# A change to a kernel

A Trainium2 kernel in raw Bass. Each change is traced through the code before it is run; then its result is given, and at the end why.

## The inputs

The reference program's inputs, by name, type and shape:

~~~text
x: float32 [8, 112, 256]
ctx_768: float32 [8, 375, 192]
g_xattn: float32 [1]
g_ffn: float32 [1]
L0_xattn_Wq: float32 [256, 256]
L0_xattn_bq: float32 [256]
L0_xattn_Wk: float32 [192, 256]
L0_xattn_bk: float32 [256]
L0_xattn_Wv: float32 [192, 256]
L0_xattn_bv: float32 [256]
L0_xattn_Wo: float32 [256, 256]
L0_xattn_bo: float32 [256]
L0_ffn_wg: float32 [256, 8]
L0_ffn_W: float32 [8, 256, 256]
L0_ffn_b: float32 [8, 256]
~~~

## The kernel

This version passes the check below. Parts that the changes do not touch are left out, as marked.

~~~python
from contextlib import ExitStack
import numpy as np
import concourse.bass as bass
from concourse import mybir
F32 = mybir.dt.float32
BF16 = mybir.dt.bfloat16
I32 = mybir.dt.int32
ALU = mybir.AluOpType
ACT = mybir.ActivationFunctionType
AX = mybir.AxisListType
B, NQ, D = 8, 112, 256
NK, DC = 375, 192
H, HD = 16, 16
E, CAP = 8, 112
# ... lines 15 to 18 left out
NCH = 3
CK = NK // NCH
G = H // 4
UNITS = G * NCH
HALF = UNITS // 2
KQ = NK + NQ
APART = 8
K_PART = (0, 0, 0, 1, 1, 2)
Q_PART = (0, 1, 2, 0, 1, 0)
NPROD = len(K_PART)
MAXROW = 128 - 2
LAID = 16 * 2 * NPROD
TWO_ONES = float(np.array([0x3F803F80], np.uint32).view(np.float32)[0])
FAR = 4096
# ... lines 33 to 41 stand in the diff
    with ExitStack() as stack:
        def sb(name, shape, dt=F32):
            return stack.enter_context(nc.sbuf_tensor(name, shape, dt))
        def ps(name, shape):
            return stack.enter_context(nc.psum_tensor(name, shape, F32))
# ... lines 47 to 53 stand in the diff
        bo_sb = sb("bo_sb", [NQ, D])
        tbo = sb("tbo", [NQ, D])
        wg_sb = sb("wg_sb", [128, 2, E])
        wT_sb = sb("wT_sb", [128, E, 2, D])
        be_sb = sb("be_sb", [NQ, E, D])
        gate_sb = sb("gate_sb", [NQ, 2])
# ... lines 60 to 66 stand in the diff
        expert_no = sb("expert_no", [NQ, B, E])
        x_sb = sb("x_sb", [NQ, B, D])
        rows = sb("rows", [NQ, B, ROW])
        ctx_sb = sb("ctx_sb", [128, RING, 2, NK])
# ... lines 71 to 77 left out
        parts_q = sb("parts_q", [128, 2, 3, 2, NQ], BF16)
        rest_k = sb("rest_k", [128, 2, NK])
        rest_q = sb("rest_q", [128, 2, NQ])
        k6_flat = sb("k6", [128, RING, H * NK], BF16)
        k6 = k6_flat[:, :, :].rearrange("p r (h n) -> p r h n", n=NK)
        q6_flat = sb("q6", [128, RING, H * NQ], BF16)
        q6 = q6_flat[:, :, :].rearrange("p r (h n) -> p r h n", n=NQ)
        v_sb = sb("v_sb", [128, RING, NCH, H, 32])
# ... lines 86 to 91 stand in the diff
        onT = sb("onT", [128, NQ * 2])
        onorm = sb("onorm", [128, 2, NQ])
# ... lines 94 to 104 left out
        slot = sb("slot", [NQ, B], I32)
        kept = sb("kept", [NQ, 1])
# ... lines 107 to 112 stand in the diff
        sc = [ps(f"sc{i}", [128, 512]) for i in range(2)]
        st = [ps(f"sT{i}", [128, 512]) for i in range(2)]
        pj = ps("pj", [128, 2, 512])
# ... lines 116 to 118 left out
        s_x12 = sem("x_1_2_loaded")
        s_xrest = sem("x_rest_loaded")
        s_gate = sem("gates_loaded")
        s_tanh = sem("tanh_ready")
        s_wk = sem("wk_loaded")
        s_wq = sem("wq_loaded")
        s_wv = sem("wv_loaded")
        s_wo = sem("wo_loaded")
        s_bo = sem("bo_loaded")
        s_tbo = sem("bo_times_tanh_ready")
        s_xbo = sem("bo_added_to_x")
# ... lines 130 to 135 stand in the diff
        s_stat = sem("variance_ready")
        s_rstd = sem("rstd_ready")
        s_xn = sem("xn_ready")
        s_xnT = sem("xnT_in_psum")
        s_xnTe = sem("xnT_ready")
        s_kq = sem("kq_in_psum")
        s_hi = sem("kq_hi_ready")
        s_rest = sem("kq_rest_ready")
        s_mid = sem("kq_mid_ready")
        s_lo = sem("kq_lo_ready")
        s_laid = [sem(f"kq_rows_laid_{r}") for r in range(RING)]
        s_v = sem("v_in_psum")
        s_ve = sem("v_ready")
        s_sc = sem("scores_in_psum")
        s_max = sem("max_taken")
        s_mhi = sem("max_hi_ready")
        s_mp = sem("max_parts_ready")
        s_mT = sem("max_parts_in_psum")
        s_mrows = sem("max_rows_ready")
        s_mrow = sem("max_rows_laid")
# ... lines 156 to 161 left out
        s_x1 = sem("x1_ready")
# ... lines 163 to 165 left out
        s_outx = sem("x1_in_out")
        s_wg = sem("wg_loaded")
# ... lines 168 to 173 left out
        s_tri = sem("triangle_ready")
        s_eno = sem("expert_numbers_ready")
# ... lines 176 to 179 left out
        s_slot = sem("slots_ready")
        s_empty = sem("empty_rows_ready")
        s_token = sem("token_numbers_ready")
# ... lines 183 to 216 left out
        XN_TURNS = (((0, 1), st[0]), ((1, 3), misc), ((3, 5), st[0]), ((5, 7), st[1]), ((7, 8), misc))
# ... lines 218 to 224 left out
        def _(sp):
# ... lines 226 to 229 left out
            def lay_keys(b, part):
                for j in range(NPROD):
                    if K_PART[j] == part:
                        sp.dma_start(k6[j:128:APART, b % RING, :, :], parts_k[:, b % 2, part, :, :])\
                          .then_inc(s_laid[b % RING], 16)
            def lay_queries(b, part):
                for j in range(NPROD):
                    if Q_PART[j] == part:
                        sp.dma_start(q6[j:128:APART, b % RING, :, :], parts_q[:, b % 2, part, :, :])\
                          .then_inc(s_laid[b % RING], 16)
            def lay(b):
                for part, ready in enumerate((s_hi, s_mid, s_lo)):
                    sp.wait_ge(ready, 2 * b + 1)
                    lay_keys(b, part)
                    sp.wait_ge(ready, 2 * b + 2)
                    lay_queries(b, part)
            def load_expert(e):
# ... lines 247 to 261 stand in the diff
                    sp.wait_ge(s_pad, 5)
                    lay(2)
# ... lines 264 to 270 stand in the diff
                    sp.wait_ge(s_st, UNITS * t)
                    lay(t + 2)
# ... lines 273 to 275 left out
                if t == 5:
                    sp.wait_ge(s_empty, 1)
                    sp.dma_start(slots.rearrange("(e c) d -> c e d", e=E), xin[:, :, :])\
                      .then_inc(s_cleared, 16)
                    sp.dma_start(be_sb[:, :, :], be.partition_broadcast(NQ)).then_inc(s_be, 16)
# ... lines 281 to 291 stand in the diff
            for e in range(E):
                sp.dma_start(xin[:, e, X1:ROW], slots[e * CAP:(e + 1) * CAP, X1:ROW])\
                  .then_inc(s_xinx[e], 16)
            sp.wait_ge(s_last, 1)
            sp.dma_start(out[B - 1, :, :], last[:, :]).then_inc(s_lastout, 16)
            sp.wait_ge(s_lastout, 16)
        @block.tensor
        def _(pe):
            def turn_xn(n):
                (lo, hi), bank = XN_TURNS[n]
                pe.wait_ge(s_xn, hi)
                for b in range(lo, hi):
                    for c in range(2):
                        at = (2 * (b - lo) + c) * NQ
                        mm = pe.transpose(bank[:, at:at + NQ], xn[:, b, c * 128:(c + 1) * 128],
                                          ident[0:NQ, 0:NQ])
                mm.then_inc(s_xnT, 1)
            def project_k(b, m):
                if m == 0:
                    pe.wait_ge(s_ctx[b % RING], 16 * (b // RING + 1))
                    if b >= 1:
                        pe.wait_ge(s_rest, 2 * b)
                        pe.wait_ge(s_ve, 2 * (b - 1))
                for c in range(2):
                    mm = pe.matmul(pj[:, m, 0:NK], wk_sb[:, c, m * 128:(m + 1) * 128],
                                   ctx_sb[:, b % RING, c, :], start=(c == 0), stop=(c == 1))
                if b == 0 and m == 1:
                    mm.then_inc(s_kq, 1)
            def project_q(b, m):
                cols = slice(m * 128, (m + 1) * 128)
# ... lines 322 to 328 stand in the diff
                at = v_psum01(b)[:, n, :, :] if n < 2 else v_psum2(b)
                for c in range(2):
                    mm = pe.matmul(at.rearrange("p h d -> p (h d)"),
                                   ctx_sb[:, b % RING, c, n * CK:(n + 1) * CK], wv_sb[:, c, :],
                                   start=(c == 0), stop=(c == 1))
                if n >= 1:
                    mm.then_inc(s_v, 1)
            def scores(b, h):
                if h == 0:
                    pe.wait_ge(s_laid[b % RING], LAID * (b // RING + 1))
                if 16 * b + h >= 2:
                    pe.wait_ge(s_max, 16 * b + h - 1)
                if h == 0 and b > 0:
                    pe.wait_ge(s_mrows, b)
                pe.matmul(sc[h % 2][0:NQ, 0:NK], q6[0:MAXROW, b % RING, h, :], k6[0:MAXROW, b % RING, h, :],
                          start=True, stop=True).then_inc(s_sc, 1)
            def turn_max(b):
# ... lines 346 to 355 stand in the diff
                    h = 4 * g + j
                    mm = pe.matmul(st[n % 2][0:CK, j * NQ:(j + 1) * NQ],
                                   k6[:, b % RING, h, c * CK:(c + 1) * CK], q6[:, b % RING, h, :],
                                   start=True, stop=True)
                mm.then_inc(s_st, 1)
            def probs_v(b, n):
                g, c = divmod(n, NCH)
                pe.wait_ge(s_p, UNITS * b + n + 1)
                if n == 0:
                    pe.wait_ge(s_ve, 2 * b + 2)
# ... lines 366 to 369 left out
                for j in range(4):
                    mm = pe.matmul(pv[32 * j:32 * j + 32, g * NQ:(g + 1) * NQ],
# ... lines 372 to 376 left out
            def half_of_probs_v(b, part):
                for n in range(part * HALF, (part + 1) * HALF):
                    probs_v(b, n)
            def through_wo(b):
                pe.wait_ge(s_on, b + 1)
                for g in range(2):
                    mm = pe.matmul(misc[0:NQ, 0:D], onorm[:, g, :], wo_sb[:, g, :],
                                   start=(g == 0), stop=(g == 1))
                mm.then_inc(s_op, 1)
            def turn_xn2(b):
                pe.wait_ge(s_xn2, b + 1)
                for c in range(2):
                    mm = pe.transpose(misc[:, c * NQ:(c + 1) * NQ],
                                      rows[:, b, c * 128:(c + 1) * 128], ident[0:NQ, 0:NQ])
                mm.then_inc(s_x2T, 1)
            def logits(b):
                pe.wait_ge(s_x2Te, b + 1)
                for c in range(2):
                    mm = pe.matmul(logits_at(b, b + 1), x2T[:, b, c, :], wg_sb[:, c, :],
                                   start=(c == 0), stop=(c == 1))
                mm.then_inc(s_lg, 1)
            def places(n):
                lo, hi = ROUTED[n]
                pe.wait_ge(s_mask, n + 1)
                at = places_at(lo, hi)
                for b in range(hi - 1):
                    own_from = max(lo, b + 1)
                    pe.matmul(at[:, (own_from - lo) * E:], every[:, :],
                              maskb[:, b:b + 1, :].to_broadcast([NQ, hi - own_from, E]),
# ... lines 406 to 417 stand in the diff
            project_q(0, 1)
# ... lines 419 to 455 stand in the diff
                            pe.wait_ge(s_ve, 2 * t + 2)
# ... lines 457 to 501 stand in the diff
                    mm = pe.transpose(sc[e % 2][:, c * CAP:(c + 1) * CAP],
                                      xin[:, e, c * 128:(c + 1) * 128], ident[0:CAP, 0:CAP])
                mm.then_inc(s_xinT, 1)
            def product(e):
                pe.wait_ge(s_xinTe, e + 1)
                if e >= 2:
                    pe.wait_ge(s_res, e - 1)
                for c in range(2):
                    mm = pe.matmul(pj[0:CAP, e % 2, 0:D], xinT[e][:, c, :], wT_sb[:, e, c, :],
                                   start=(c == 0), stop=(c == 1))
                mm.then_inc(s_y, 1)
            def dense(n):
                for c in range(2):
                    mm = pe.matmul(dense_banks[n][0:NQ, :], x2T[:, B - 1, c, :],
                                   wT_sb[:, 2 * n:2 * n + 2, c, :], start=(c == 0), stop=(c == 1))
# ... lines 517 to 559 stand in the diff
                (lo, hi), bank = XN_TURNS[n]
                act.wait_ge(s_xnT, n + 1)
                leave(xnT[:, lo:hi, :, :].rearrange("p b c n -> p (b c n)"),
                      bank[:, 0:2 * (hi - lo) * NQ], s_xnTe)
            def leave_hi_k(b):
                act.wait_ge(s_kq, k_done(b))
                if b >= 2:
                    act.wait_ge(s_laid[(b - 2) % RING], LAID * ((b - 2) // RING + 1))
# ... lines 568 to 585 left out
            def probs(b, n):
                act.wait_ge(s_st, UNITS * b + n + 1)
                if b >= 1:
                    act.wait_ge(s_pv, 2 * (b - 1) + n // HALF + 1)
                nc.scalar.activation(prob[0:CK, n, :], st[n % 2][0:CK, 0:4 * NQ], ACT.Exp,
                                     scale=SCALE).then_inc(s_p, 1)
            def leave_max_rows(b):
                act.wait_ge(s_mT, b + 1)
# ... lines 594 to 599 stand in the diff
            def router_exp(n):
                lo, hi = ROUTED[n]
                act.wait_ge(s_shift, n + 1)
                nc.scalar.activation(expd[:, lo:hi, :], shifted[:, lo:hi, :], ACT.Exp).then_inc(s_exp, 1)
            leave_xnT(0)
# ... lines 605 to 665 stand in the diff
            def link(ins):
                chained[0] += 1
                ins.then_inc(s_chain, 1)
                dve.wait_ge(s_chain, chained[0])
# ... lines 670 to 676 left out
            def normalise(n, lo, hi):
                dve.wait_ge(s_rstd, n + 1)
                for b in range(lo, hi):
                    nc.vector.scalar_tensor_tensor(xn[:, b, :], x_sb[:, b, :], mv1[:, b, 0:1],
                                                   rs1[:, b:b + 1].to_broadcast([NQ, D]),
                                                   ALU.subtract, ALU.mult).then_inc(s_xn, 1)
# ... lines 683 to 688 left out
            def rest_of_q(b):
                dve.wait_ge(s_hi, 2 * b + 2)
                nc.vector.tensor_tensor(rest_q[:, :, :], q_psum(b), parts_q[:, b % 2, 0, :, :],
                                        ALU.subtract).then_inc(s_rest, 1)
            def take_max(b, h):
                dve.wait_ge(s_sc, 16 * b + h + 1)
                nc.vector.tensor_reduce(nmax[:, h:h + 1], sc[h % 2][0:NQ, 0:NK], axis=AX.X, op=ALU.max,
                                        negate=True).then_inc(s_max, 1)
            def split_max(b):
                dve.wait_ge(s_max, 16 * (b + 1))
                if b >= 1:
                    dve.wait_ge(s_mT, b)
                nc.vector.tensor_copy(mparts[:, 0, :], nmax[:, :]).then_inc(s_mhi, 1)
# ... lines 702 to 707 stand in the diff
                turned = pvT[:, :].rearrange("p (k i) -> p k i", i=32)
# ... lines 709 to 718 left out
            def add_x(b):
                dve.wait_ge(s_op, b + 1)
                nc.vector.scalar_tensor_tensor(rows[:, b, X1:X1 + D], misc[0:NQ, 0:D], tanh_sb[:, 0:1],
                                               x_sb[:, b, :], ALU.mult, ALU.add).then_inc(s_x1, 1)
                dve.wait_ge(s_x1, b + 1)
                link(nc.vector.bn_stats(st2[:, b, :], rows[:, b, X1:X1 + D]))
                nc.vector.bn_aggr(mv2[:, b, :], st2[:, b, :]).then_inc(s_stat2, 1)
            def normalise_2(b):
# ... lines 727 to 733 stand in the diff
                dve.wait_ge(s_lg, hi)
                link(nc.vector.tensor_reduce(lmax[:, lo:hi], lg, axis=AX.X, op=ALU.max))
                top = lmax[:, lo:hi].unsqueeze(2).to_broadcast(each)
                nc.vector.tensor_tensor(shifted[:, lo:hi, :], lg, top, ALU.subtract).then_inc(s_shift, 1)
                link(nc.vector.tensor_tensor(hit[:, lo:hi, :], lg, top, ALU.is_equal))
                link(nc.vector.scalar_tensor_tensor(cand[:, lo:hi, :], hit[:, lo:hi, :], -float(E),
                                                    expert_no[:, lo:hi, :], ALU.mult, ALU.add))
                link(nc.vector.tensor_reduce(idx[:, lo:hi], cand[:, lo:hi, :], axis=AX.X, op=ALU.min))
# ... lines 742 to 747 stand in the diff
                link(nc.vector.tensor_scalar(rows[:, lo:hi, GATE], esum[:, lo:hi], tanh_sb[:, 1:2], None,
# ... lines 749 to 755 left out
            def assign(n):
                lo, hi = ROUTED[n]
                nc.vector.tensor_scalar(first[:, lo:hi], idx[:, lo:hi], float(E), float(CAP),
                                        ALU.add, ALU.mult)
                find_places(n)
                nc.vector.tensor_scalar(lost[:, lo:hi], place[:, lo:hi], float(CAP), float(FAR),
                                        ALU.is_ge, ALU.mult)
                link(nc.vector.tensor_tensor(slotf[:, lo:hi], first[:, lo:hi], place[:, lo:hi], ALU.add))
                nc.vector.tensor_tensor(slot[:, lo:hi], slotf[:, lo:hi], lost[:, lo:hi], ALU.add)\
                    .then_inc(s_slot, 1)
            def weigh_last():
                b = B - 1
                find_places(2)
                link(nc.vector.scalar_tensor_tensor(kept[:, :], place[:, b:b + 1], float(CAP),
                                                    rows[:, b, GATE:GATE + 1], ALU.is_lt, ALU.mult))
# ... lines 771 to 777 stand in the diff
            dve.wait_ge(s_x, 16)
            statistics(0, 1)
            normalise(0, 0, 1)
            rest_of_k(0)
# ... lines 782 to 797 stand in the diff
                    if t == 0 and n == 7:
                        dve.wait_ge(s_tanh, 1)
# ... lines 800 to 827 stand in the diff
                dve.wait_ge(s_xinx[e], 16)
                nc.vector.scalar_tensor_tensor(yb[:, e, :], be_sb[:, e, :], xin[:, e, GATE:GATE + 1],
                                               xin[:, e, X1:X1 + D], ALU.mult, ALU.add).then_inc(s_yb, 1)
            def result(e):
                dve.wait_ge(s_yb, e + 1)
                dve.wait_ge(s_y, e + 1)
# ... lines 834 to 847 stand in the diff
            dve.wait_ge(s_bias, 1)
            link(nc.vector.tensor_tensor(last[:, :], misc[0:NQ, 0:D], rows[:, B - 1, X1:X1 + D], ALU.add))
            for e in range(E):
                dve.wait_ge(s_dense, e // 2 + 1)
                ins = nc.vector.scalar_tensor_tensor(
# ... lines 853 to 858 left out
        def _(pool):
            chained = [0]
            def link(ins):
                chained[0] += 1
                ins.then_inc(s_pchain, 1)
                pool.wait_ge(s_pchain, chained[0])
# ... lines 865 to 867 left out
            def first_rstd(n, lo, hi):
                pool.wait_ge(s_stat, n + 1)
                rstd(ve1, mv1, rs1, lo, hi).then_inc(s_rstd, 1)
# ... lines 871 to 878 left out
            def normalise_2(b):
                pool.wait_ge(s_stat2, b + 1)
                link(rstd(ve2, mv2, rs2, b, b + 1))
                nc.gpsimd.tensor_scalar(rows[:, b, 0:D], rows[:, b, X1:X1 + D], mv2[:, b, 0:1],
                                        rs2[:, b:b + 1], ALU.subtract, ALU.mult).then_inc(s_xn2, 1)
# ... lines 884 to 888 left out
            link(nc.gpsimd.memset(ident[:, :], 0.0))
            nc.gpsimd.affine_select(out=ident[:, :], in_=ident[:, :], compare_op=ALU.not_equal,
# ... lines 891 to 914 stand in the diff
                if t == 0:
# ... lines 916 to 920 left out
                if t == 1:
# ... lines 922 to 931 left out
                    nc.gpsimd.iota(expert_no[:, :, :], pattern=[[0, B], [1, E]], base=0,
                                   channel_multiplier=0, allow_small_or_imprecise_dtypes=True)\
                        .then_inc(s_eno, 1)
                if t == 7:
                    pool.wait_ge(s_cleared, 16)
                    pool.wait_ge(s_slot, 1)
# ... lines 938 to 940 left out
            pool.wait_ge(s_slot, 2)
# ... lines 942 to 948 stand in the diff
                    out_rows, bass.IndirectOffsetOnAxis(
# ... lines 950 to 987 left out
~~~

## The check

Each version is built for the chip and then run in the instruction-level simulator with its race detector on. The run must end, and the outputs must be finite and agree with the reference within bounds. A version can fail by a data race, a semaphore race, a deadlock, NaN or inf, wrong values, a read of memory that it has not written, or a refusal by the build. The simulator fills memory that was never written with NaN and refuses most reads of bytes that still belong to an earlier tile. The race detector takes semaphore waits and drains, with what follows from them, as order. Queue order serves between TensorE's matmuls and transposes, except in the row-tile case below; on another engine it does not order a compute instruction's write after an earlier compute instruction's read, whatever the distance. It also counts as data races, when nothing orders them, two engines on one PSUM bank and 32-partition quadrant, reads included; two matmuls from different row tiles of one tiling mode into one bank and quadrant; and two Pool instructions in which different Q7 cores both read or both write the same 16 partitions, the cores being counted from each operand's start partition. A wait on an engine's compute instruction covers its earlier compute instructions. Most reads of SBUF or PSUM bytes last written under another tensor's name are refused, padding included.

## Change 1, to the kernel above

~~~diff
--- before.py
+++ after.py
@@ -33,9 +33,18 @@
 RING = 3
 ROW = 2 * D + 2
 GATE, TOKEN, X1 = D, D + 1, D + 2
-HEADS = ((0, 1), (2, 3), (), (4, 5), (6,), (7, 8), (9, 10), (11,), (12, 13), (14, 15), (), ())
-ROUTED = ((0, 5), (5, 7), (7, 8))
+HEADS = ((0, 1), (2, 3), (4,), (5, 6), (7,), (8, 9), (10, 11), (12,), (13, 14), (15,), (), ())
+LATE_HEADS = ((0, 1), (2, 3), (4, 5), (6, 7), (8, 9), (10,), (11, 12), (13,), (14, 15), (), (), ())
+UNIT = tuple((n,) for n in range(UNITS))
+TWO_UNITS = tuple((2 * n, 2 * n + 1) if n < HALF else () for n in range(UNITS))
+LAST = B - 1
+FIRST_OF_LAST = ((), (), (), (), (), (), (), (0,), (1,), (2, 3), (4,), (5,))
+ROUTED = ((0, 6), (6, 7), (7, 8))
 SENT = B - 1
+def heads_in(t, n):
+    return (HEADS if t + 2 < B else LATE_HEADS)[n]
+def units_in(t, n):
+    return (UNIT if t + 2 < B else TWO_UNITS)[n]
 def build(nc, x, ctxT, gx, gf, wq, bq, wk, wv, wo, bo, wg, wT, be, out):
     slots = nc.dram_tensor("slots", (SLOTS, ROW), F32).ap()
     out_rows = out.rearrange("b n d -> (b n) d")
@@ -47,7 +56,8 @@
         def sem(name):
             return stack.enter_context(nc.semaphore(name))
         wq_sb = sb("wq_sb", [128, 2, D])
-        bq_sb = sb("bq_sb", [1, D])
+        bq_rows = sb("bq_rows", [128, D], BF16)
+        ones_b = sb("ones_b", [128, NQ], BF16)
         wk_sb = sb("wk_sb", [128, 2, D])
         wv_sb = sb("wv_sb", [128, 2, D])
         wo_sb = sb("wo_sb", [128, 2, D])
@@ -60,7 +70,6 @@
         tanh_sb = sb("tanh_sb", [NQ, 2])
         ident = sb("ident", [128, 128])
         ident_b = sb("ident_b", [NQ, NQ], BF16)
-        ones_row = sb("ones_row", [1, NQ])
         half = sb("half", [NQ, B])
         before = sb("before", [NQ, NQ], BF16)
         every = sb("every", [NQ, NQ], BF16)
@@ -86,6 +95,7 @@
         nmax = sb("nmax", [NQ, H])
         mparts = sb("mparts", [NQ, 2, H], BF16)
         mrows = sb("mrows", [2 * H, NQ], BF16)
+        last_mrows = sb("last_mrows", [H, 2, NQ], BF16)
         prob = sb("prob", [128, UNITS, 4 * NQ])
         pvT = sb("pvT", [128, NQ * G])
         rden = sb("rden", [128, NQ * G // 32])
@@ -107,6 +117,9 @@
         mix = sb("mix", [NQ, E])
         mixT = sb("mixT", [E, NQ])
         xin = sb("xin", [CAP, E, ROW])
+        bq_sb, bq_rest = prob[0:3, 0, 0:D], prob[0:3, 1, 0:D]
+        bq_part = prob[0:3, 2, 0:D].bitcast(BF16).rearrange("p (j n) -> p j n", j=2)
+        ones_row = prob[0:1, 3, 0:NQ]
         x2T, yb, res, own, last, be8 = xnT, xn, x_sb, hit, bo_sb, tbo[0:E, :]
         st2, mv2, ve2, rs2, slotf = st1, mv1, ve1, rs1, first
         xinT = [xnT[:, e, :, :] for e in range(E - 1)] + [xnT[:, B, :, :]]
@@ -130,6 +143,8 @@
         s_ident = sem("identity_ready")
         s_cones = sem("ones_below_ctx_ready")
         s_dconst = sem("vector_constants_ready")
+        s_bq = sem("query_bias_parts_ready")
+        s_bqz = sem("query_bias_rows_cleared")
         s_pad = sem("spare_rows_ready")
         s_vones = sem("v_ones_ready")
         s_ctx = [sem(f"ctx_{r}_loaded") for r in range(RING)]
@@ -247,15 +262,22 @@
                 sp.dma_start(wT_sb[:, e, :, :], wT[e].rearrange("c p f -> p c f")).then_inc(s_wT, 16)
             sp.dma_start(wk_sb[:, :, :], wk.rearrange("c p n -> p c n")).then_inc(s_wk, 16)
             load_ctx(0)
-            sp.dma_start(x_sb[:, 1:3, :], x.rearrange("b p d -> p b d")[:, 1:3, :]).then_inc(s_x12, 16)
             sp.dma_start(wv_sb[:, :, :], wv.rearrange("c p n -> p c n")).then_inc(s_wv, 16)
             load_ctx(1)
+            sp.dma_start(x_sb[:, 1:3, :], x.rearrange("b p d -> p b d")[:, 1:3, :]).then_inc(s_x12, 16)
             sp.dma_start(x_sb[:, 3:B, :], x.rearrange("b p d -> p b d")[:, 3:B, :]).then_inc(s_xrest, 16)
             sp.wait_ge(s_pad, 2)
-            lay(0)
+            for part, ready in enumerate((s_hi, s_mid, s_lo)):
+                sp.wait_ge(ready, 1)
+                lay_keys(0, part)
             load_ctx(2)
+            for n, g in enumerate((gx, gf)):
+                sp.dma_start(gate_sb[:, n:n + 1], g.partition_broadcast(NQ)).then_inc(s_gate, 16)
+            sp.dma_start(bo_sb[:, :], bo.partition_broadcast(NQ)).then_inc(s_bo, 16)
             sp.wait_ge(s_pad, 4)
             lay(1)
+            sp.dma_start(wo_sb[:, :, :], wo).then_inc(s_wo, 16)
+            sp.dma_start(wg_sb[:, :, :], wg.rearrange("c p e -> p c e")).then_inc(s_wg, 16)
             out_v = out.rearrange("b n d -> n b d")
             for t in range(B + 1):
                 if t == 0:
@@ -264,7 +286,7 @@
                 if t + 3 < B:
                     sp.wait_ge(s_v, 2 * t + 2)
                     load_ctx(t + 3)
-                if t < B:
+                if t < LAST:
                     sp.wait_ge(s_mrows, t + 1)
                     sp.dma_start(q6[MAXROW:128, t % RING, :, :], mrows[:, :]).then_inc(s_mrow, 16)
                 if 1 <= t and t + 2 < B:
@@ -281,11 +303,14 @@
                     sp.wait_ge(s_xbo, 1)
                     sp.dma_start(be8, be).then_inc(s_be8, 16)
                 if t == 6:
-                    sp.wait_ge(s_x1, 5)
-                    sp.dma_start(out_v[:, 0:5, :], rows[:, 0:5, X1:X1 + D]).then_inc(s_outx, 16)
-            for b in (5, 6):
-                sp.wait_ge(s_x1, b + 1)
-                sp.dma_start(out_v[:, b, :], rows[:, b, X1:X1 + D]).then_inc(s_outx, 16)
+                    sp.wait_ge(s_x1, 6)
+                    sp.dma_start(out_v[:, 0:6, :], rows[:, 0:6, X1:X1 + D]).then_inc(s_outx, 16)
+            for part in range(2):
+                sp.wait_ge(s_mrows, LAST + part + 1)
+                sp.dma_start(q6[MAXROW:128, LAST % RING, part * 8:part * 8 + 8, :], last_mrows[:, part, :])\
+                  .then_inc(s_mrow, 16)
+            sp.wait_ge(s_x1, 7)
+            sp.dma_start(out_v[:, 6, :], rows[:, 6, X1:X1 + D]).then_inc(s_outx, 16)
             sp.wait_ge(s_scat, 16 * SENT)
             for e in range(E):
                 sp.dma_start(xin[:, e, 0:X1], slots[e * CAP:(e + 1) * CAP, 0:X1]).then_inc(s_xin[e], 16)
@@ -322,7 +347,10 @@
                 at = q_psum(b)[:, m, :]
                 for c in range(2):
                     pe.matmul(at, wq_sb[:, c, cols], xnT[:, b, c, :], start=(c == 0), stop=False)
-                mm = pe.matmul(at, bq_sb[:, cols], ones_row[:, :], start=False, stop=True)
+                if b == 0:
+                    mm = pe.matmul(at, bq_sb[0:1, cols], ones_row, start=False, stop=True)
+                else:
+                    mm = pe.matmul(at, bq_rows[:, cols], ones_b[:, :], start=False, stop=True)
                 if m == 1:
                     mm.then_inc(s_kq, 1)
             def project_v(b, n):
@@ -346,10 +374,18 @@
                 pe.wait_ge(s_mp, b + 1)
                 pe.matmul(sc[0][0:2 * H, 0:NQ], mparts[:, :, :].rearrange("p j h -> p (j h)"),
                           ident_b[:, :], start=True, stop=True).then_inc(s_mT, 1)
+            def turn_last_max(part):
+                pe.wait_ge(s_mp, LAST + part + 1)
+                if part == 0:
+                    pe.wait_ge(s_ve, 2 * B)
+                pe.matmul(pj[0:H, part, 0:NQ], mparts[:, :, part * 8:part * 8 + 8],
+                          ident_b[:, :], start=True, stop=True).then_inc(s_mT, 1)
             def scores_T(b, n):
                 g, c = divmod(n, NCH)
                 if n == 0:
                     pe.wait_ge(s_mrow, 16 * (b + 1))
+                if b == LAST and n == HALF:
+                    pe.wait_ge(s_mrow, 16 * (b + 2))
                 if UNITS * b + n >= 2:
                     pe.wait_ge(s_p, UNITS * b + n - 1)
                 for j in range(4):
@@ -406,12 +442,12 @@
                               start=(b == 0), stop=False, skip_group_check=True)
                 pe.matmul(at, before[:, :], maskb[:, lo:hi, :], start=False, stop=True,
                           skip_group_check=True).then_inc(s_place, 1)
-            pe.wait_ge(s_ident, 1)
-            turn_xn(0)
             pe.wait_ge(s_wk, 16)
             pe.wait_ge(s_dconst, 1)
             project_k(0, 0)
             project_k(0, 1)
+            pe.wait_ge(s_ident, 1)
+            turn_xn(0)
             pe.wait_ge(s_wq, 32)
             pe.wait_ge(s_xnTe, 1)
             project_q(0, 0)
@@ -419,37 +455,37 @@
             pe.wait_ge(s_wv, 16)
             for n in range(NCH):
                 project_v(0, n)
-            turn_xn(1)
-            pe.wait_ge(s_cones, 1)
+            pe.wait_ge(s_cones, 2)
             project_k(1, 0)
             project_k(1, 1)
+            turn_xn(1)
+            pe.wait_ge(s_bq, 1)
             pe.wait_ge(s_xnTe, 2)
             project_q(1, 0)
             project_q(1, 1)
-            for n in (2, 3, 4):
-                turn_xn(n)
             pe.wait_ge(s_ve, 2)
-            for t in range(B + 1):
-                front, attend = t < B, t >= 1
-                ahead = t + 2 < B
+            for t in range(B):
                 if t == 1:
                     pe.wait_ge(s_wo, 16)
                     pe.wait_ge(s_wg, 16)
-                if t == B:
-                    break
                 for n in range(UNITS):
-                    if n == 0 and t >= 2:
+                    heads = heads_in(t, n)
+                    if n == 0 and t >= 2 and t < LAST:
                         half_of_probs_v(t - 2, 1)
-                    heads = HEADS[n]
                     for h in heads[0:1]:
                         scores(t, h)
-                    if ahead:
-                        if n in (1, 2):
-                            project_k(t + 2, n - 1)
-                        if n in (3, 4):
+                    if t + 2 < B:
+                        if n in (0, 1):
+                            project_k(t + 2, n)
+                        if n in (2, 3):
+                            if t == 0 and n == 2:
+                                turn_xn(2)
                             if t == 0 and n == 3:
+                                turn_xn(3)
+                            if t == 1 and n == 2:
+                                turn_xn(4)
                                 pe.wait_ge(s_xnTe, len(XN_TURNS))
-                            project_q(t + 2, n - 3)
+                            project_q(t + 2, n - 2)
                     if t + 1 < B and n in (7, 8, 9):
                         if n == 7:
                             pe.wait_ge(s_rest, min(2 * t + 6, 2 * B))
@@ -457,45 +493,54 @@
                         project_v(t + 1, n - 7)
                     for h in heads[1:]:
                         scores(t, h)
-                    if attend:
-                        scores_T(t - 1, n)
-                    if t >= 2:
+                    if t >= 1:
+                        for u in units_in(t, n):
+                            scores_T(t - 1, u)
+                    if t == LAST:
+                        for u in FIRST_OF_LAST[n]:
+                            scores_T(LAST, u)
+                    if 2 <= t < LAST:
                         if n == 3:
-                            if t == 7:
-                                pe.wait_ge(s_slot, 1)
                             through_wo(t - 2)
+                        if n == 7:
+                            turn_xn2(t - 2)
                         if n == 8:
-                            turn_xn2(t - 2)
+                            logits(t - 2)
+                    if t < 6 and t >= 1 and n == HALF:
+                        half_of_probs_v(t - 1, 0)
+                    if t >= 6:
+                        if n == 4:
+                            half_of_probs_v(t - 1, 0)
+                        if n == 7:
+                            half_of_probs_v(t - 1, 1)
                         if n == 10:
-                            logits(t - 2)
-                    if t == 7 and n == 1:
-                        pe.wait_ge(s_tri, 2)
-                        places(0)
-                    if attend and n == HALF:
-                        half_of_probs_v(t - 1, 0)
-                    if n == 10:
+                            through_wo(t - 1)
+                    if t == LAST:
+                        if n == 1:
+                            turn_xn2(LAST - 2)
+                        if n == 3:
+                            logits(LAST - 2)
+                        if n == 4:
+                            turn_last_max(0)
+                        if n == 5:
+                            pe.wait_ge(s_tri, 2)
+                            places(0)
+                        if n == 9:
+                            turn_last_max(1)
+                    elif n == 10:
                         turn_max(t)
-            half_of_probs_v(B - 2, 1)
-            for n in range(UNITS):
-                scores_T(B - 1, n)
-                if n == 3:
-                    through_wo(B - 2)
-                if n == 5:
-                    for u in range(0, 3):
-                        probs_v(B - 1, u)
-                if n == 6:
-                    turn_xn2(B - 2)
-                if n == 8:
-                    for u in range(3, 6):
-                        probs_v(B - 1, u)
-                    logits(B - 2)
-                if n == 11:
+            turn_xn2(LAST - 1)
+            for u in range(HALF, UNITS):
+                scores_T(LAST, u)
+                if u == HALF:
+                    half_of_probs_v(LAST, 0)
+                if u == HALF + 1:
+                    logits(LAST - 1)
+                if u == HALF + 4:
                     places(1)
-            half_of_probs_v(B - 1, 1)
+            half_of_probs_v(LAST, 1)
             def turn_expert(e):
                 pe.wait_ge(s_xin[e], 16)
-                if e == 0:
-                    pe.wait_ge(s_mrows, B)
                 if e >= 2:
                     pe.wait_ge(s_xinTe, e - 1)
                 for c in range(2):
@@ -517,43 +562,39 @@
                 mm.then_inc(s_dense, 1)
             pe.wait_ge(s_wT, 16 * E)
             pe.wait_ge(s_slot, 2)
-            through_wo(B - 1)
             turn_expert(0)
             turn_expert(1)
             product(0)
-            turn_xn2(B - 1)
+            through_wo(LAST)
             turn_expert(2)
             product(1)
-            logits(B - 1)
             turn_expert(3)
             product(2)
             turn_expert(4)
             product(3)
-            places(2)
+            turn_xn2(LAST)
             turn_expert(5)
             product(4)
+            logits(LAST)
             turn_expert(6)
             product(5)
+            places(2)
+            turn_expert(7)
+            product(6)
             pe.wait_ge(s_mix, 1)
             pe.transpose(misc[0:E, 0:NQ], mix[:, :], ident[0:NQ, 0:NQ]).then_inc(s_mixT, 1)
-            turn_expert(7)
-            product(6)
+            product(7)
+            dense(0)
             pe.wait_ge(s_mixTe, 1)
             pe.wait_ge(s_be8, 16)
             pe.matmul(misc[0:NQ, 0:D], mixT[:, :], be8, start=True, stop=True).then_inc(s_bias, 1)
-            product(7)
-            for n in range(4):
+            for n in range(1, 4):
                 dense(n)
         @block.scalar
         def _(act):
             act.dma_start(x_sb[:, 0, :], x[0, :, :]).then_inc(s_x, 16)
             act.dma_start(wq_sb[:, :, :], wq.rearrange("c p n -> p c n")).then_inc(s_wq, 16)
-            act.dma_start(bq_sb[:, :], bq).then_inc(s_wq, 16)
-            for n, g in enumerate((gx, gf)):
-                act.dma_start(gate_sb[:, n:n + 1], g.partition_broadcast(NQ)).then_inc(s_gate, 16)
-            act.dma_start(bo_sb[:, :], bo.partition_broadcast(NQ)).then_inc(s_bo, 16)
-            act.dma_start(wo_sb[:, :, :], wo).then_inc(s_wo, 16)
-            act.dma_start(wg_sb[:, :, :], wg.rearrange("c p e -> p c e")).then_inc(s_wg, 16)
+            act.dma_start(bq_sb, bq[0, :].partition_broadcast(3)).then_inc(s_wq, 16)
             def leave(dst, src, signal):
                 nc.scalar.activation(dst, src, ACT.Copy).then_inc(signal, 1)
             def leave_xnT(n):
@@ -594,6 +635,15 @@
                 if b >= 1:
                     act.wait_ge(s_mrow, 16 * b)
                 leave(mrows[:, :], sc[0][0:2 * H, 0:NQ], s_mrows)
+            def leave_last_max(part):
+                act.wait_ge(s_mT, LAST + part + 1)
+                leave(last_mrows[:, part, :], pj[0:H, part, 0:NQ], s_mrows)
+            def lay_queries_0(part, ready):
+                act.wait_ge(ready, 2)
+                for j in range(NPROD):
+                    if Q_PART[j] == part:
+                        act.dma_start(q6[j:128:APART, 0, :, :], parts_q[:, 0, part, :, :])\
+                          .then_inc(s_laid[0], 16)
             def leave_x2T(b):
                 act.wait_ge(s_x2T, b + 1)
                 leave(x2T[:, b, :, :].rearrange("p c n -> p (c n)"), misc[:, 0:2 * NQ], s_x2Te)
@@ -605,61 +655,76 @@
             leave_hi_k(0)
             leave_hi_q(0)
             leave_mid_k(0)
+            act.wait_ge(s_pad, 2)
+            lay_queries_0(0, s_hi)
             leave_mid_q(0)
-            act.wait_ge(s_gate, 32)
-            nc.scalar.activation(tanh_sb[:, :], gate_sb[:, :], ACT.Tanh).then_inc(s_tanh, 1)
             leave_v01(0)
             leave_v2(0)
+            lay_queries_0(1, s_mid)
+            lay_queries_0(2, s_lo)
             leave_xnT(1)
             leave_hi_k(1)
             leave_hi_q(1)
             leave_mid_k(1)
             leave_mid_q(1)
-            for n in (2, 3, 4):
-                leave_xnT(n)
+            act.wait_ge(s_gate, 32)
+            nc.scalar.activation(tanh_sb[:, :], gate_sb[:, :], ACT.Tanh).then_inc(s_tanh, 1)
             for t in range(B):
                 for n in range(UNITS):
                     if t >= 1:
-                        probs(t - 1, n)
+                        for u in units_in(t, n):
+                            probs(t - 1, u)
+                    if t == LAST:
+                        for u in FIRST_OF_LAST[n]:
+                            probs(LAST, u)
+                    if t == 0 and n == 2:
+                        leave_xnT(2)
+                    if t == 0 and n == 3:
+                        leave_xnT(3)
+                    if t == 1 and n == 2:
+                        leave_xnT(4)
                     if t + 2 < B:
-                        if n == 5:
+                        if n == 4:
                             leave_hi_k(t + 2)
                             leave_hi_q(t + 2)
                         if n == 6:
                             leave_mid_k(t + 2)
                             leave_mid_q(t + 2)
-                    if t == 7 and n == 1:
-                        router_exp(0)
-                    if t >= 2 and n == 8:
+                    if 2 <= t < LAST and n == 7:
                         leave_x2T(t - 2)
+                    if t == LAST:
+                        if n == 1:
+                            leave_x2T(LAST - 2)
+                        if n == 4:
+                            leave_last_max(0)
+                            router_exp(0)
+                        if n == 9:
+                            leave_last_max(1)
                     if t + 1 < B:
                         if n == 9:
                             leave_v01(t + 1)
                         if n == 10:
                             leave_v2(t + 1)
-                    if n == 10:
-                        leave_max_rows(t)
-            for n in range(UNITS):
-                probs(B - 1, n)
-                if n == 6:
-                    leave_x2T(B - 2)
-                if n == 9:
+                            leave_max_rows(t)
+            for u in range(HALF, UNITS):
+                probs(LAST, u)
+                if u == HALF:
+                    leave_x2T(LAST - 1)
+                if u == HALF + 3:
                     router_exp(1)
             def leave_expert(e):
                 act.wait_ge(s_xinT, e + 1)
                 leave(xinT[e].rearrange("p c n -> p (c n)"), sc[e % 2][:, 0:2 * CAP], s_xinTe)
-            leave_expert(0)
-            leave_expert(1)
-            leave_x2T(B - 1)
-            leave_expert(2)
-            leave_expert(3)
-            router_exp(2)
+            for e in range(4):
+                leave_expert(e)
             leave_expert(4)
+            leave_x2T(LAST)
             leave_expert(5)
             leave_expert(6)
+            router_exp(2)
+            leave_expert(7)
             act.wait_ge(s_mixT, 1)
             leave(mixT[:, :], misc[0:E, 0:NQ], s_mixTe)
-            leave_expert(7)
         @block.vector
         def _(dve):
             chained = [0]
@@ -702,6 +767,24 @@
                 dve.wait_ge(s_mhi, b + 1)
                 nc.vector.tensor_tensor(mparts[:, 1, :], nmax[:, :], mparts[:, 0, :], ALU.subtract)\
                     .then_inc(s_mp, 1)
+            def split_last_max(part):
+                these = slice(part * 8, part * 8 + 8)
+                dve.wait_ge(s_max, 16 * LAST + 8 * (part + 1))
+                if part == 0:
+                    dve.wait_ge(s_mT, LAST)
+                nc.vector.tensor_copy(mparts[:, 0, these], nmax[:, these]).then_inc(s_mhi, 1)
+                dve.wait_ge(s_mhi, LAST + part + 1)
+                nc.vector.tensor_tensor(mparts[:, 1, these], nmax[:, these], mparts[:, 0, these],
+                                        ALU.subtract).then_inc(s_mp, 1)
+            def split_query_bias():
+                dve.wait_ge(s_wq, 32)
+                link(nc.vector.tensor_copy(bq_part[:, 0, :], bq_sb))
+                link(nc.vector.tensor_tensor(bq_rest, bq_sb, bq_part[:, 0, :], ALU.subtract))
+                link(nc.vector.tensor_copy(bq_part[:, 1, :], bq_rest))
+                dve.wait_ge(s_bqz, 1)
+                link(nc.vector.tensor_tensor(bq_rows[0:3, :], bq_rest, bq_part[:, 1, :], ALU.subtract))
+                link(nc.vector.tensor_copy(bq_rows[0:2, :], bq_part[0:2, 1, :]))
+                nc.vector.tensor_copy(bq_rows[0:1, :], bq_part[0:1, 0, :]).then_inc(s_bq, 1)
             def normalise_heads(b):
                 dve.wait_ge(s_pv, 2 * b + 2)
                 blocks = NQ * G // 32
@@ -727,7 +810,7 @@
                 dve.wait_ge(s_rstd2, b - 5)
                 nc.vector.tensor_scalar(rows[:, b, 0:D], rows[:, b, X1:X1 + D], mv2[:, b, 0:1],
                                         rs2[:, b:b + 1], ALU.subtract, ALU.mult).then_inc(s_xn2, 1)
-            def route(n):
+            def top_expert(n):
                 lo, hi = ROUTED[n]
                 lg = logits_at(lo, hi).rearrange("p (b e) -> p b e", e=E)
                 each = [NQ, hi - lo, E]
@@ -742,6 +825,8 @@
                 nc.vector.tensor_tensor(maskb[:, lo:hi, :], cand[:, lo:hi, :],
                                         idx[:, lo:hi].unsqueeze(2).to_broadcast(each), ALU.is_equal)\
                     .then_inc(s_mask, 1)
+            def gates(n):
+                lo, hi = ROUTED[n]
                 dve.wait_ge(s_exp, n + 1)
                 link(nc.vector.tensor_reduce(esum[:, lo:hi], expd[:, lo:hi, :], axis=AX.X, op=ALU.add))
                 link(nc.vector.reciprocal(esum[:, lo:hi], esum[:, lo:hi]))
@@ -771,7 +856,7 @@
                 nc.vector.tensor_scalar(mix[:, :], maskb[:, b, :], kept[:, :], None, ALU.mult)\
                     .then_inc(s_mix, 1)
             nc.vector.memset(ctx_sb[96:128, 0, :, :], 1.0)
-            nc.vector.memset(ones_row[:, :], 1.0).then_inc(s_dconst, 1)
+            nc.vector.memset(ones_row, 1.0).then_inc(s_dconst, 1)
             nc.vector.memset(q6_flat[:, 0, :].bitcast(F32), 0.0).then_inc(s_pad, 1)
             dve.wait_ge(s_ident, 1)
             nc.vector.tensor_copy(ident_b[:, :], ident[0:NQ, 0:NQ]).then_inc(s_dconst, 1)
@@ -782,16 +867,18 @@
             rest_of_q(0)
             dve.wait_ge(s_x12, 16)
             statistics(1, 3)
-            normalise(1, 1, 3)
             dve.wait_ge(s_xrest, 16)
             statistics(3, B)
-            normalise(2, 3, B)
+            normalise(1, 1, 3)
+            split_query_bias()
             rest_of_k(1)
             rest_of_q(1)
             for t in range(B):
                 for n in range(UNITS):
-                    for h in HEADS[n]:
+                    for h in heads_in(t, n):
                         take_max(t, h)
+                    if t == 0 and n == 0:
+                        normalise(2, 3, B)
                     if t + 2 < B and n == 5:
                         rest_of_k(t + 2)
                         rest_of_q(t + 2)
@@ -800,28 +887,34 @@
                         dve.wait_ge(s_bo, 16)
                         nc.vector.tensor_scalar(tbo[:, :], bo_sb[:, :], tanh_sb[:, 0:1], None, ALU.mult)\
                             .then_inc(s_tbo, 1)
-                    if t == 7 and n == 0:
-                        dve.wait_ge(s_eno, 1)
-                        dve.wait_ge(s_token, 1)
-                        route(0)
-                    if t == 7 and n == 1:
-                        assign(0)
-                    if t >= 2 and n == 1:
+                    if 2 <= t < LAST and n == 1:
                         normalise_heads(t - 2)
-                    if t >= 2 and n == 4:
+                    if 2 <= t < LAST and n == 4:
                         if t == 2:
                             dve.wait_ge(s_xbo, 1)
                         add_x(t - 2)
-                    if n == 9:
+                    if t >= 6:
+                        if n == 8:
+                            normalise_heads(t - 1)
+                        if n == 10:
+                            add_x(t - 1)
+                    if t == LAST:
+                        if n == 3:
+                            split_last_max(0)
+                            dve.wait_ge(s_eno, 1)
+                            dve.wait_ge(s_token, 1)
+                            top_expert(0)
+                        if n == 5:
+                            gates(0)
+                            assign(0)
+                        if n == 8:
+                            split_last_max(1)
+                    elif n == 9:
                         split_max(t)
-            normalise_heads(B - 2)
-            add_x(B - 2)
-            normalise_2(B - 2)
-            route(1)
+            normalise_2(LAST - 1)
+            top_expert(1)
+            gates(1)
             assign(1)
-            normalise_heads(B - 1)
-            add_x(B - 1)
-            normalise_2(B - 1)
             dve.wait_ge(s_be, 16)
             def add_bias(e):
                 dve.wait_ge(s_xin[e], 16)
@@ -834,14 +927,22 @@
                 nc.vector.scalar_tensor_tensor(res[:, e, :], pj[0:CAP, e % 2, 0:D],
                                                xin[:, e, GATE:GATE + 1], yb[:, e, :],
                                                ALU.mult, ALU.add).then_inc(s_res, 1)
+            normalise_heads(LAST)
             add_bias(0)
             add_bias(1)
+            add_x(LAST)
             result(0)
+            normalise_2(LAST)
             add_bias(2)
             result(1)
-            route(2)
+            add_bias(3)
+            result(2)
+            add_bias(4)
+            result(3)
+            top_expert(2)
+            gates(2)
             weigh_last()
-            for e in range(2, E):
+            for e in range(4, E):
                 if e + 1 < E:
                     add_bias(e + 1)
                 result(e)
@@ -891,24 +992,28 @@
                                     fill=1.0, base=0, pattern=[[-1, 128]],
                                     channel_multiplier=1).then_inc(s_ident, 1)
             link(nc.gpsimd.memset(half[:, :], -0.5))
+            first_rstd(0, 0, 1)
             nc.gpsimd.memset(k6_flat[:, 0, :].bitcast(F32), TWO_ONES).then_inc(s_pad, 1)
-            first_rstd(0, 0, 1)
             pool.wait_ge(s_rstd, 1)
             nc.gpsimd.memset(ctx_sb[96:128, 1:RING, :, :], 1.0).then_inc(s_cones, 1)
             pool.wait_ge(s_cones, 1)
+            nc.gpsimd.memset(bq_rows[:, :].bitcast(F32), 0.0).then_inc(s_bqz, 1)
+            nc.gpsimd.memset(ones_b[:, :].bitcast(F32), TWO_ONES).then_inc(s_cones, 1)
             lo_k(0)
             lo_q(0)
+            first_rstd(1, 1, 3)
+            first_rstd(2, 3, B)
             nc.gpsimd.memset(k6_flat[:, 1, :].bitcast(F32), TWO_ONES).then_inc(s_pad, 1)
             nc.gpsimd.memset(q6_flat[:, 1:RING, :].bitcast(F32), 0.0).then_inc(s_pad, 1)
-            first_rstd(1, 1, 3)
-            first_rstd(2, 3, B)
             lo_k(1)
             lo_q(1)
             nc.gpsimd.memset(k6_flat[:, 2, :].bitcast(F32), TWO_ONES).then_inc(s_pad, 1)
             nc.gpsimd.memset(v_sb[:, :, :, :, HD:32], 1.0).then_inc(s_vones, 1)
             for t in range(B):
-                if t >= 2 and t - 2 < B - 2:
+                if 2 <= t < LAST:
                     normalise_2(t - 2)
+                if t == LAST:
+                    normalise_2(LAST - 2)
                 if t + 2 < B:
                     lo_k(t + 2)
                     lo_q(t + 2)
@@ -942,7 +1047,7 @@
             scatter(*ROUTED[1])
             pool.wait_ge(s_stat2, B)
             rstd(ve2, mv2, rs2, B - 1, B).then_inc(s_rstd2, 1)
-            pool.wait_ge(s_outx, 48)
+            pool.wait_ge(s_outx, 32)
             for e in range(E):
                 pool.wait_ge(s_res, e + 1)
                 nc.gpsimd.indirect_dma_start(
~~~

### Trace

1. Hunks in order.
- Constants: `HEADS` is repacked; `LATE_HEADS`, `UNIT`, `TWO_UNITS`, `FIRST_OF_LAST`, `heads_in` and `units_in` are new; `ROUTED` becomes (0,6),(6,7),(7,8).
- SBUF: `bq_rows` and `ones_b` are added (BF16, 128 partitions), as is `last_mrows`. `bq_sb`, `bq_rest`, `bq_part` and `ones_row` become views of `prob`.
- Semaphores: `s_bq` and `s_bqz`.
- SP: x[1:3] loads later; the keys of batch 0 stay on SP; gates, bo, wo and wg move here from ACT; the last batch's max rows go out in two DMAs; `out` is stored as 0:6, then 6.
- PE: a bf16 bias matmul for b>=1, `turn_last_max`, reordered turns and projections, two units per slot in t=6 and 7, and a new tail.
- ACT: `lay_queries_0`, `leave_last_max`, new order.
- DVE: `split_last_max`, `split_query_bias`, `route` divided into `top_expert` and `gates`, new order.
- Pool: `first_rstd(0, 0, 1)` moves above the `k6_flat[:, 0, :]` memset; memsets of `bq_rows` and `ones_b` are added; the other `first_rstd` calls move up; the `s_outx` wait falls from 48 to 32.

2. Do the head tables cover every head? `HEADS` gives 0,1|2,3|4|5,6|7|8,9|10,11|12|13,14|15, so head 15 is in slot 9, where DVE runs `split_max(t)` after its `take_max` calls. `LATE_HEADS` ends with 14,15 in slot 8. `split_last_max(0)` at n=3 needs s_max 16*7+8=120; heads 0..7 are in slots 0..3. `split_last_max(1)` at n=8 needs 128, and heads 14,15 are taken in slot 8. All 16 are covered on both engines.

3. Do the `prob` views collide with the first probabilities? `probs(0, 0)` on ACT waits `s_st` >= 1, which comes from PE's `scores_T(0, 0)` at t=1. PE has by then issued `project_q(0, *)`, which reads `bq_sb[0:1]` and `ones_row`, and passed `pe.wait_ge(s_bq, 1)`, which follows all DVE reads of `bq_part` and `bq_rest`. The tensor name is `prob` throughout. `ones_row` is written before `s_dconst` 1, which PE waits for, and `bq_sb` before `s_wq` 32. No conflict.

4. Is `bq_rows` right? Rows 0:3 get the low part, rows 0:2 are overwritten with the middle, and row 0 with the high part, the first two linked. Every operand starts at partition 0. DVE waits `s_bqz` before the first write, so rows 3..127 are zero, and `ones_b` is all ones: the sum is high+middle+low. The memset of `ones_b` is the second `s_cones` increment, and PE waits `s_cones` 2 before `project_k(1, 0)`, hence before the first bf16 bias matmul.

5. Can `s_mrow` be met by the wrong DMA? Batches 0..6 give 112. Part 0 gives 128, and `scores_T(LAST, 0)` at n=7 waits 128. Part 1's DMA waits `s_mrows` 9, which follows `turn_last_max(1)` at PE's n=9, issued after that wait. Part 1 cannot supply any of those counts. Unit HALF then waits 144 in the tail. `last_mrows` has 16 rows (j, h) against 2x8 rows of `q6`, in the same order.

6. Does the accelerated tail reuse `prob` too early? At t=7, n=7, `probs(LAST, 0)` waits `s_pv` 2*6+0+1=13, given by `half_of_probs_v(6, 0)` at PE's n=4. FIRST_OF_LAST runs units 0..5 in slots 7..11, and the tail takes 6..11, whose wait is 14, from n=7. The counts agree.

7. `s_laid[0]` now takes increments from SP (keys) and ACT (queries). PE waits for the whole `LAID`=192, 6 key plus 6 query DMAs of 16 each, so no partial count serves. ACT waits `s_pad` 2 before its queries, as SP does before its keys.

8. Now Pool's opening, whose order changed. Before, the sequence was the `k6_flat[:, 0, :]` memset, `first_rstd(0, 0, 1)`, `pool.wait_ge(s_rstd, 1)`, and the memset of `ctx_sb[96:128, 1:RING, :, :]`. That wait on the rstd instruction covered the earlier k6 memset as well. After, the sequence is:
`first_rstd(0, 0, 1)`
`nc.gpsimd.memset(k6_flat[:, 0, :].bitcast(F32), TWO_ONES).then_inc(s_pad, 1)`
`pool.wait_ge(s_rstd, 1)`
`nc.gpsimd.memset(ctx_sb[96:128, 1:RING, :, :], 1.0).then_inc(s_cones, 1)`
The wait now concerns an instruction before the k6 memset, so it covers only that one and those before it.

9. Does this missing order matter, given that the two memsets write different tensors? The k6 memset starts at partition 0 and spans 128, so cores 6 and 7 write partitions 96..127. The ctx memset starts at partition 96 with 32 partitions, so, counted from its start, cores 0 and 1 write 96..127. Different Q7 cores thus both write the same 16-partition groups, which the check counts as a data race unless ordered. The Trainium skill's GPSIMD page says that consecutive Pool instructions are no barrier between the cores: a core begins the next instruction as soon as its own share ends.

10. Could another wait close it? The k6 memset's only signal is `s_pad`, and Pool waits on `s_pad` nowhere between the two lines. `link` is on neither memset. `first_rstd` precedes both, so a wait inside the unprinted `rstd` body cannot cover the later k6 memset. No wait on another engine is carried back to Pool here, since `s_rstd` comes from Pool itself. The pair is unordered on every schedule.

11. Following Pool lines: `pool.wait_ge(s_cones, 1)` still stands between the ctx memset and the full-height memsets of `bq_rows` and `ones_b`, so that side is closed. Those two start at partition 0, like the k6 memsets after them, so the same cores meet the same partitions.

12. The `s_outx` total: 0:6 gives 16 and batch 6 gives 16, matching the wait for 32.

13. Weighing: the heads, bias parts, max rows and tail counts closed. The Pool swap leaves the k6 memset and the ctx memset unordered from the first microseconds, with different cores writing partitions 96..127. The forecast is that the race detector reports this data race first.

Verdict before the run: it fails with a data race (chance of passing: 5 in 100).

### Result

The version was refused by the build.

~~~text
AssertionError: matmul: the stationary operand (lhsT) lowers to [[32, 112], [16, 2], [1, 8]], which must be a [K, M] pattern with exactly one free dimension (got 3 dims including the partition dim); slice or rearrange lhsT so its free dims merge (the compiler back end: "RHS AP can only have one free dimension")
  line 1091, in kernel: build(nc, *args)
  line 323, in build: @block.tensor
  line 524, in _: turn_last_max(0)
  line 381, in turn_last_max: pe.matmul(pj[0:H, part, 0:NQ], mparts[:, :, part * 8:part * 8 + 8],
~~~

## Trying a fix

The message refuses `turn_last_max(0)`. `mparts` is [112, 2, 16], so `mparts[:, :, part * 8:part * 8 + 8]` lowers to 112 partitions, then [16, 2] and [1, 8]. Eight elements are taken from each run of 16, so these two dimensions cannot merge. Change 1 added this slice; `turn_max` takes all 16 and merges. The stationary operand must have exactly one free dimension, yet keep high rows before rest rows. For the last batch, `mparts[:, part, :]` can hold eight high parts and then eight rests, which costs no memory. `s_mT` at `LAST` already orders the rewrite after `turn_max(6)`. Separately, steps 8 to 10 hold: the two Pool memsets are unordered. `s_pad` reaches 2 only when DVE's first `q6_flat` memset and Pool's first `k6_flat` memset have finished.

~~~diff
--- before.py
+++ after.py
@@ -379,5 +379,5 @@
                 if part == 0:
                     pe.wait_ge(s_ve, 2 * B)
-                pe.matmul(pj[0:H, part, 0:NQ], mparts[:, :, part * 8:part * 8 + 8],
+                pe.matmul(pj[0:H, part, 0:NQ], mparts[:, part, :],
                           ident_b[:, :], start=True, stop=True).then_inc(s_mT, 1)
             def scores_T(b, n):
@@ -773,7 +773,7 @@
                 if part == 0:
                     dve.wait_ge(s_mT, LAST)
-                nc.vector.tensor_copy(mparts[:, 0, these], nmax[:, these]).then_inc(s_mhi, 1)
+                nc.vector.tensor_copy(mparts[:, part, 0:8], nmax[:, these]).then_inc(s_mhi, 1)
                 dve.wait_ge(s_mhi, LAST + part + 1)
-                nc.vector.tensor_tensor(mparts[:, 1, these], nmax[:, these], mparts[:, 0, these],
+                nc.vector.tensor_tensor(mparts[:, part, 8:16], nmax[:, these], mparts[:, part, 0:8],
                                         ALU.subtract).then_inc(s_mp, 1)
             def split_query_bias():
@@ -996,4 +996,5 @@
             nc.gpsimd.memset(k6_flat[:, 0, :].bitcast(F32), TWO_ONES).then_inc(s_pad, 1)
             pool.wait_ge(s_rstd, 1)
+            pool.wait_ge(s_pad, 2)
             nc.gpsimd.memset(ctx_sb[96:128, 1:RING, :, :], 1.0).then_inc(s_cones, 1)
             pool.wait_ge(s_cones, 1)
~~~

The operand becomes 112 partitions by 16 contiguous elements, and output row 8j + h still matches the order in which `last_mrows` is laid into `q6`. Part 1 writes elements 16 to 31 while part 0 reads 0 to 15, so the halves do not meet. The `s_pad` wait cannot deadlock, since DVE reaches its first `q6_flat` memset without a wait on Pool. The build stopped before any simulation, so a fault in the reordered tail or in left-out bank choices may still show. Chance of passing: 62 in 100.

The patched version deadlocked.

~~~text
DeadlockException: Deadlock detected!
simulate(): machine quiescent with 61 timeline(s) still parked — deadlock:
  core 0 I-119: parked on SemWait { wait: SyncWait { sync_type: semaphore, id: 142, ant_name: Some("max_rows_ready"), wait_mode: sem_ge_imm, wait_value: Some(2), wait_reg: None }, receive_overhead_ns: 0 }
  core 0 I-1980: parked on SemWait { wait: SyncWait { sync_type: semaphore, id: 144, ant_name: Some("scoresT_in_psum"), wait_mode: sem_ge_imm, wait_value: Some(3), wait_reg: None }, receive_overhead_ns: 8 }
  core 0 I-1982: parked on DeviceAcquire { device: Engine { engine: Activation, component: WAIT_STAGE }, role: OTHER, parts: DeviceParts { mask: 65535, mode: 0 } }
  core 0 I-1984: parked on DeviceAcquire { device: Engine { engine: Activation, component: WAIT_STAGE }, role: OTHER, parts: DeviceParts { mask: 65535, mode: 0 } }
[cut]
~~~

### A second try, on top of the first

The first fault is gone: the build accepts the operand, and a deadlock it hid now shows. I-1980 waits `scoresT_in_psum` (`s_st`) at 3. That is ACT's `probs(0, 2)` at t=1, n=2, since `probs(b, n)` waits 12b + n + 1. Only `scores_T(0, 2)` raises it so far. In that slot PE first issues `turn_xn(4)` and waits `s_xnTe` at 5, the length of `XN_TURNS`. The fifth count comes from `leave_xnT(4)`, which change 1 placed behind `probs(0, 2)` on ACT. I-119, `max_rows_ready` at 2, is SP waiting for batch 1 behind this ring; the message is cut after ACT's queued entries. ACT must empty turn 4 before `probs(0, 2)`. The end of ACT's slot 1 does that and keeps PE's order. Turns 2 and 3 run at t=0, where ACT has no `probs`.

~~~diff
--- before.py
+++ after.py
@@ -682,5 +682,5 @@
                     if t == 0 and n == 3:
                         leave_xnT(3)
-                    if t == 1 and n == 2:
+                    if t == 1 and n == 1:
                         leave_xnT(4)
                     if t + 2 < B:
~~~

After `probs(0, 1)`, ACT waits `s_xnT` at 5. PE reaches `turn_xn(4)` through `scores_T(0, 1)` and `scores(1, 4)`, neither of which needs anything ACT does later, so the ring is open. DVE normalised the last batch at t=0. The printed waits of t=6, t=7 and the tail show no second ring when followed slot by slot. Races on PSUM banks assigned in left-out lines remain the main risk, because the run stopped at t=1. Chance of passing: 66 in 100.

The patched version passed the check.

The patched version passed in the simulator; it was not run on a chip. Moving `leave_xnT(4)` cures the ring. `probs(0, 2)` followed PE's fifth turn before the move too, because PE issues `scores_T(0, 2)` after `turn_xn(4)`. PE could instead wait for `s_xnTe` 3 there, as `project_q(3, 0)` reads only batch 3, which turn 2 covers, and for all five later; no run tried this, and some uses of the PSUM banks stand in left-out lines. No run tested the `s_pad` wait alone; it also orders the ctx memset after DVE's `q6_flat` memset, more than the Pool pair needs.

## Why change 1 failed

Two rules decide. The build's message gives the first: a stationary operand must have exactly one free dimension after lowering. Two free dims like these, each with a count above 1, merge only if the outer step equals the inner step times the inner count. Here 8 is not 16. The older `turn_max` was protected because it takes every element of `mparts`.

The second is that an engine issues in program order. Two engines that each wait for something the other issues only after its own wait never go on. Before the change, `turn_xn` and `leave_xnT` of turns 2 to 4 stood before the `for t` loops on both engines, so no `probs` could come between.

On a chip. The build refuses this version, so no program exists and nothing reaches a chip.

The trace in hindsight. No step tested the operands of `turn_last_max`. Step 5 counted its semaphores and matched "16 rows (j, h) against 2x8 rows of `q6`", taking the slice as a legal lhsT.

Step 13 ranked a simulator finding first, although a build refusal precedes any simulation. The Pool pair of steps 8 to 10 follows from the stated check, but no run showed it: the first try closed it in the same patch as the operand, before any simulation.

The trace also missed the ring at t=1, n=2, which the second run showed. Step 1 named the reordered turns on PE and the new order on ACT, but no step laid the two orders of one slot side by side.

To carry over. When a change slices a tensor's inner dim for a matmul's stationary operand, write out the step and count of each free dim and check that they merge into one. Do this before tracing semaphores, since the build refuses first. Then, for every wait moved into a loop slot, list what each engine issues before it, in that slot and in the slots before, and look for a ring.
